# A change to a kernel

A Trainium2 kernel in raw Bass. Each change is traced through the code before it is run; then its result is given, and at the end why.

## The inputs

The reference program's inputs, by name, type and shape:

~~~text
L0_attn_a_x: float32 [2, 1024, 128]
L0_attn_a_wq: float32 [128, 1024]
L0_attn_a_wk: float32 [128, 256]
L0_attn_a_wv: float32 [128, 256]
L0_attn_a_wo: float32 [1024, 128]
L0_attn_b_W_qkv: float32 [128, 3072]
L0_attn_b_W_out: float32 [1024, 128]
L0_ffn_wqkv: float32 [2, 128, 1536]
L0_ffn_q_scale: float32 [2, 64]
L0_ffn_k_scale: float32 [2, 64]
L0_ffn_wo: float32 [2, 512, 128]
L0_ffn_ln_g: float32 [2, 128]
L0_ffn_ln_b: float32 [2, 128]
L0_ffn_w1: float32 [2, 128, 682]
L0_ffn_b1: float32 [2, 682]
L0_ffn_w2: float32 [2, 341, 128]
L0_ffn_b2: float32 [2, 128]
L1_attn_a_w_qkv: float32 [128, 384]
L1_attn_a_b_qkv: float32 [384]
L1_attn_a_w_proj: float32 [128, 128]
L1_attn_a_b_proj: float32 [128]
L1_attn_b_ln1_g: float32 [128]
L1_attn_b_ln1_b: float32 [128]
L1_attn_b_Wqkv: float32 [128, 384]
L1_attn_b_bqkv: float32 [384]
L1_attn_b_Wo: float32 [128, 128]
L1_attn_b_bo: float32 [128]
L1_attn_b_ln2_g: float32 [128]
L1_attn_b_ln2_b: float32 [128]
L1_attn_b_W1: float32 [128, 512]
L1_attn_b_b1: float32 [512]
L1_attn_b_W2: float32 [512, 128]
L1_attn_b_b2: float32 [128]
L1_ffn_gate_w: bfloat16 [32, 128]
L1_ffn_bias: float32 [32]
L1_ffn_W1: bfloat16 [32, 128, 64]
L1_ffn_W3: bfloat16 [32, 128, 64]
L1_ffn_W2: bfloat16 [32, 64, 128]
L1_ffn_sw1: bfloat16 [64, 128]
L1_ffn_sw3: bfloat16 [64, 128]
L1_ffn_sw2: bfloat16 [128, 64]
L2_attn_a_Wq: float32 [128, 128]
L2_attn_a_bq: float32 [128]
L2_attn_a_Wk: float32 [128, 128]
L2_attn_a_bk: float32 [128]
L2_attn_a_Wv: float32 [128, 128]
L2_attn_a_bv: float32 [128]
L2_attn_b_Wq: float32 [128, 128]
L2_attn_b_bq: float32 [128]
L2_attn_b_Wk: float32 [128, 128]
L2_attn_b_bk: float32 [128]
L2_attn_b_Wv: float32 [128, 128]
L2_attn_b_bv: float32 [128]
L2_attn_b_Wo: float32 [128, 128]
L2_attn_b_bo: float32 [128]
L2_ffn_W1: float32 [512, 128]
L2_ffn_b1: float32 [512]
L2_ffn_W2: float32 [128, 512]
L2_ffn_b2: float32 [128]
L2_ffn_scale: float32 []
L3_attn_a_k: float32 [1, 512, 128]
L3_attn_a_v: float32 [1, 512, 128]
L3_attn_a_scale_factor: float32 [1]
L3_attn_a_dropout_p: float32 [1]
L3_attn_b_W_dq: float32 [64, 128]
L3_attn_b_W_uq: float32 [128, 64]
L3_attn_b_W_dkv: float32 [64, 128]
L3_attn_b_W_uk: float32 [128, 64]
L3_attn_b_W_uv: float32 [128, 64]
L3_attn_b_W_o: float32 [128, 128]
L3_ffn_q_node_w: float32 [15, 128]
L3_ffn_q_node_b: float32 [15]
L3_ffn_q_w1: float32 [16, 128, 64]
L3_ffn_q_b1: float32 [16, 64]
L3_ffn_q_w2: float32 [16, 64, 128]
L3_ffn_q_b2: float32 [16, 128]
L3_ffn_k_node_w: float32 [15, 128]
L3_ffn_k_node_b: float32 [15]
L3_ffn_k_w1: float32 [16, 128, 64]
L3_ffn_k_b1: float32 [16, 64]
L3_ffn_k_w2: float32 [16, 64, 128]
L3_ffn_k_b2: float32 [16, 128]
L3_ffn_v_node_w: float32 [15, 128]
L3_ffn_v_node_b: float32 [15]
L3_ffn_v_w1: float32 [16, 128, 64]
L3_ffn_v_b1: float32 [16, 64]
L3_ffn_v_w2: float32 [16, 64, 128]
L3_ffn_v_b2: float32 [16, 128]
~~~

## The kernel

This version passes the check below. Parts that the changes do not touch are left out, as marked.

~~~python
from contextlib import ExitStack, contextmanager
import numpy as np
import concourse.bass as bass
from concourse import mybir
F32 = mybir.dt.float32
BF16 = mybir.dt.bfloat16
ALU = mybir.AluOpType
ACT = mybir.ActivationFunctionType
AX_X = mybir.AxisListType.X
P = 128
S = 1024
NT = S // P
HALF = 512
NH = S // HALF
# ... lines 15 to 18 left out
QPH = HALF // P
# ... lines 20 to 33 left out
        self.QS, self.KS = sb("q_pieces", [P, 4, S], BF16), sb("k_pieces", [P, 4, S], BF16)
        self.T1, self.T2 = sb("turned", [P, S]), sb("squares", [P, S])
# ... lines 36 to 38 left out
        self.coef64 = sb("piece_coefs64", [P, 3])
# ... lines 40 to 49 left out
        self.rest = self.HT[:, 0:2, :]
# ... lines 51 to 81 left out
        self.before = sb("before", [P, P])
# ... lines 83 to 85 left out
        self.first = sb("first_rows", [P, 3, P], BF16)
# ... lines 87 to 89 left out
        self.PS = ctx.enter_context(nc.psum_tensor("psum", [P, 8, HALF], F32))
    def banks(self, first, n=2):
# ... lines 92 to 117 left out
        def _(sp):
            for dst, src in todo:
                sp.dma_start(dst[:], src).then_inc(loaded, 16)
            sp.dma_start(c.H[:, 0:6, :], d["c_masks"]).then_inc(loaded, 16)
            sp.dma_start(c.Y[:, 0:3, :], d["c_first"]).then_inc(loaded, 16)
            sp.dma_start(c.onehot[96:100, :], d["c_ident"][0:4, 0:4]).then_inc(loaded, 16)
        @block.vector
        def _(dve):
            dve.memset(c.ones[:, :], 1.0).then_inc(const_set, 1)
            dve.memset(c.negmax_row[:, :, :], 0.0).then_inc(const_set, 1)
            dve.memset(c.carry[0][:, :], 0.0).then_inc(const_set, 1)
            dve.memset(c.carry[1][:, :], 0.0).then_inc(const_set, 1)
            dve.wait_ge(loaded, 16 * (len(todo) + 3))
            dve.tensor_copy(c.identb[:, :], c.ident[:, :]).then_inc(const_set, 1)
            dve.tensor_copy(c.masks[:, :, :], c.H[:, 0:6, :]).then_inc(const_set, 1)
            dve.tensor_copy(c.first[:, :, :], c.Y[:, 0:3, :]).then_inc(const_set, 1)
# ... lines 134 to 136 left out
        def _(sp):
            sp.dma_start(c.X[:, :, :], one(c.dram["x"], b).rearrange("(t p) d -> p t d", p=P)).then_inc(loaded, 16)
            sp.wait_ge(loaded, 16)
# ... lines 140 to 142 left out
        def _(sp):
            sp.dma_start(one(c.dram["out"], b).rearrange("(t p) d -> p t d", p=P), c.X[:, :, :]).then_inc(stored, 16)
            sp.wait_ge(stored, 16)
# ... lines 146 to 148 left out
        def _(dve):
            dve.tensor_tensor(target[:, :, :], target[:, :, :], part, ALU.add).then_inc(added, 1)
# ... lines 151 to 153 left out
        def _(dve):
            dve.tensor_copy(c.H[:, :, 0:64], src[:, :, 0:64]).then_inc(done, 1)
            dve.memset(c.H[0:1, 0:1, 64:P], 0.0).then_inc(done, 1)
        @block.sync
        def _(sp):
            sp.dma_start(c.H[1:P, :, 64:P], src[0:P - 1, :, 64:P]).then_inc(moved, 16)
            sp.dma_start(c.H[0:1, 1:NT, 64:P], src[P - 1:P, 0:NT - 1, 64:P]).then_inc(moved, 16)
            sp.wait_ge(moved, 32)
def norm_and_turn(c, src, norm=None, gains=None, shift=False):
    with c.stage("ln_loaded", "ln_stats_done", "ln_aggr_done", "ln_root", "ln_rstd_done",
# ... lines 164 to 169 left out
            def _(sp):
                sp.dma_start(c.gcols[:, 0:2], gains).then_inc(loaded, 16)
# ... lines 172 to 188 left out
        def _(pe):
            for t in range(NT):
                if norm is not None:
                    pe.wait_ge(normed, t + 1)
                pe.transpose(tiles[:, t, :], src_t[:, t, :], c.ident[:, :]).then_inc(turned, 1)
        @block.scalar
        def _(act):
# ... lines 196 to 206 left out
            for h in range(NH):
                act.wait_ge(turned, (h + 1) * (NT // NH))
                part = c.XT[:, h * HALF:(h + 1) * HALF]
# ... lines 210 to 232 left out
        def _(dve):
            dve.memset(c.VA[:, :, :], 1.0).then_inc(ones_set, 1)
def project(c, w, heads, bias=None, rope=None, xpos=None):
    turned = rope is not None or xpos is not None
    slots = 5 if turned else 3
    with c.stage("w_loaded", "projected", "rope_one", "rope_two", "rope_sum", "squared", "norm_summed",
# ... lines 239 to 251 left out
        def _(sp):
            sp.dma_start(c.W[:, 0:slots, :], w).then_inc(loaded, 16)
            if bias is not None:
                cols, row = bias
                sp.dma_start(c.bcols[:, 0:slots - 1], cols).then_inc(b_loaded, 16)
                sp.dma_start(c.vbias[:, :], row.partition_broadcast(P)).then_inc(b_loaded, 16)
# ... lines 258 to 326 left out
        def _(act):
            for n, (out, short) in enumerate(outs):
                act.wait_ge(projected, step * (n + 1))
                if xpos is not None:
                    act.wait_ge(one_done, n + 1)
                    if n:
                        act.wait_ge(norm_summed, n)
                        act.wait_ge(v_out, n)
# ... lines 335 to 337 left out
                    act.wait_ge(v_out, n + 1)
# ... lines 339 to 347 left out
            for h in range(heads.n):
                if bias is None:
                    act.activation(v_to(h), v_from(h), ACT.Copy).then_inc(v_out, 1)
def attend(c, heads, out_at):
    units = [(h, half) for h in range(heads.n) for half in range(NH)]
    QPH = HALF // P
    pitch = P // heads.n
    work = []
    for u, (h, half) in enumerate(units):
        for k in range(heads.key_tiles):
            cols = [q - half * QPH for q in range(half * QPH, (half + 1) * QPH)
# ... lines 359 to 361 left out
    first = [min(i for i, x in enumerate(work) if x[0] == u) for u in range(len(units))] + [len(work)]
    RING = QPH + 1
    first_index = {32: 0, 64: 1, 128: 2}[pitch]
    with c.stage("rows_ready", "rows_read", "scores_ready", "probs_ready", "pv_done",
# ... lines 366 to 373 left out
        def _(pe):
# ... lines 375 to 421 left out
            def weighted(n):
# ... lines 423 to 427 left out
                for j in range(lo, hi):
                    bank, col = o_at(j)
# ... lines 430 to 451 left out
        def _(act):
            for n, (u, k, lo, hi) in enumerate(work):
                act.wait_ge(scores_ready, n + 1)
                if n >= 3:
                    act.wait_ge(pv_done, n - 2)
                act.activation(c.probs[:, n % 3, lo * P:hi * P], c.PS[:, 4 + n % 2, lo * P:hi * P], ACT.Exp,
                               scale=heads.scale).then_inc(probs_ready, 1)
        @block.vector
        def _(dve):
# ... lines 461 to 474 left out
            def divide(u):
# ... lines 476 to 484 left out
                if d < P:
                    dve.reciprocal(c.rden[:, :, :], o[:, :, d:d + 1]).then_inc(rden_done, 1)
                    dve.wait_ge(rden_done, u + 1)
                    dve.tensor_tensor(out_at(h, half), o[:, :, 0:d], c.rden[:, :, :].to_broadcast([P, QPH, d]),
                                      ALU.mult).then_inc(out_done, 1)
# ... lines 490 to 502 left out
def project_out(c, target, w, bias=None):
    with c.stage("wo_loaded", "ctx_turned", "ctx_out", "y_ready", "y_added") as \
            (block, loaded, turned, ctx_out, y_ready, y_added):
        @block.sync
        def _(sp):
            sp.dma_start(c.WO[:, :], w).then_inc(loaded, 16)
            if bias is not None:
                sp.dma_start(c.vbias[:, :], bias.partition_broadcast(P)).then_inc(loaded, 16)
        @block.tensor
        def _(pe):
            for t in range(NT):
                pe.transpose(c.tiles(0)[:, t, :], c.CTX[:, t, :], c.ident[:, :]).then_inc(turned, 1)
            pe.wait_ge(loaded, 32 if bias is not None else 16)
            for t in range(NT):
                if t % (NT // NH) == 0:
                    pe.wait_ge(ctx_out, t // (NT // NH) + 1)
                pe.matmul(c.tiles(2)[:, t, :], c.CT[:, t * P:(t + 1) * P], c.WO[:, :],
                          start=True, stop=True).then_inc(y_ready, 1)
        @block.scalar
        def _(act):
            for h in range(NH):
                act.wait_ge(turned, (h + 1) * (NT // NH))
                act.activation(c.CT[:, h * HALF:(h + 1) * HALF], c.PS[:, h, :], ACT.Copy).then_inc(ctx_out, 1)
        @block.vector
        def _(dve):
            if bias is not None:
                dve.wait_ge(loaded, 32)
                dve.tensor_tensor(target[:, :, :], target[:, :, :], c.vbias[:, None, :].to_broadcast([P, NT, P]),
                                  ALU.add).then_inc(y_added, 1)
                dve.wait_ge(y_added, 1)
            for h in range(NH):
                dve.wait_ge(y_ready, (h + 1) * (NT // NH))
                t = slice(h * (NT // NH), (h + 1) * (NT // NH))
                dve.tensor_tensor(target[:, t, :], target[:, t, :], c.tiles(2)[:, t, :], ALU.add).then_inc(y_added, 1)
def head_norms(c, w, scales):
    n_heads = w.shape[-1] // 64
    with c.stage("w_loaded", "scales_loaded", "natural_ready", "square_done", "square_summed", "norm_root", "norm_clip", "norm_inv") as \
# ... lines 540 to 544 left out
        def _(sp):
            sp.dma_start(w_sb, w).then_inc(loaded, 16)
            sp.dma_start(c.gcols[:, :], scales).then_inc(scales_loaded, 16)
            sp.wait_ge(scales_loaded, 16)
        @block.tensor
        def _(pe):
            pe.wait_ge(loaded, 16)
            for t in range(NT):
                if t >= 4:
                    pe.wait_ge(squared, t - 3)
                for h in range(NH):
                    mm = pe.matmul(c.PS[:, 2 * (t % 4) + h, :], c.XT[:, t * P:(t + 1) * P],
                                   w_sb[:, h * HALF:(h + 1) * HALF], start=True, stop=True)
                mm.then_inc(natural, 1)
        @block.scalar
        def _(act):
            for t in range(NT):
                act.wait_ge(natural, t + 1)
                if t >= 2:
                    act.wait_ge(summed, t - 1)
                act.activation(squares[t % 2], c.banks(2 * (t % 4)), ACT.Square).then_inc(squared, 1)
            act.wait_ge(summed, NT)
            act.activation(norms, norms, ACT.Sqrt).then_inc(root, 1)
        @block.vector
        def _(dve):
            for t in range(NT):
                dve.wait_ge(squared, t + 1)
                dve.tensor_reduce(c.gates[:, t, 0:n_heads], squares[t % 2].rearrange("p (h d) -> p h d", d=64),
                                  AX_X, ALU.add).then_inc(summed, 1)
            dve.wait_ge(root, 1)
            dve.tensor_scalar(norms, norms, 1e-12, None, ALU.max).then_inc(clipped, 1)
            dve.wait_ge(clipped, 1)
            dve.reciprocal(norms, norms).then_inc(inverted, 1)
# ... lines 578 to 590 stand in the diff
        self.slots = 4 * self.per_item + 1
        self.sel_rows = None if sel is None else sel.shape[1]
        self.loads = 1 if sel is None else 2
        self.xs = (c.QT[:, 0:HALF], c.QT[:, HALF:S], c.KT[:, 0:HALF])
# ... lines 595 to 600 stand in the diff
    def bank(self, T):
        return (2 + 2 * (T % 2 if self.alone else 0)) if self.turned else 2 + T % 2
    def load(self, sp, pair):
        c = self.c
        sp.dma_start(c.W[:, 0:self.slots, :], one(self.w, pair)).then_inc(self.w_loaded, 16)
        if self.sel is not None:
            sp.dma_start(c.SEL[0:self.sel_rows, :, :], one(self.sel, pair)).then_inc(self.w_loaded, 16)
    def tensor(self, pe, s, kind, t, loaded):
        c, T = self.c, self.PARTS * s + t
        if kind == "part":
            n, h, side, cols = self.item(T)
            if t == 0:
                if loaded:
                    pe.wait_ge(self.w_loaded, 16 * loaded)
                if s:
                    pe.wait_ge(self.v_out, 2 * s)
            elif self.turned and not (self.alone and t == 1):
# ... lines 618 to 620 left out
            if not self.turned and t >= 2:
                pe.wait_ge(self.rest_done, T - 1)
            for x in range(self.per_item):
                mm = pe.matmul(c.PS[:, self.bank(T) + x, :], c.W[:, self.per_item * n + x, :], c.XT[:, cols],
                               start=True, stop=True)
            mm.then_inc(self.projected, 1)
            if self.xpos is not None:
                pe.wait_ge(self.sel_cast, s + 1)
                if T:
                    pe.wait_ge(self.turn_sum, T)
                pe.matmul(c.PS[:, 1, :], c.selb[0:self.sel_rows, n, :], c.gatesT[0:self.sel_rows, cols],
                          start=True, stop=True).then_inc(self.norm_rows, 1)
        elif kind == "values":
            last = self.PARTS * (s + 1)
            pe.wait_ge(self.turn_sum if self.turned else self.rest_done, last)
# ... lines 636 to 638 left out
            mm.then_inc(self.v_ready, 1)
    def scalar(self, act, s, kind, t):
        c, T, last = self.c, self.PARTS * s + t, self.PARTS * (s + 1)
        q_pieces, k_pieces = self.sets[s][0:2]
        if kind == "part":
            n, h, side, cols = self.item(T)
            act.wait_ge(self.turn_sum if self.turned else self.projected, T + 1)
            source = self.xs[T % 3] if self.turned else c.PS[:, self.bank(T), :]
            if side == 0:
                if T >= 2:
                    act.wait_ge(self.rest_done, T - 1)
                act.activation(self.tops[T % 2], source, ACT.Copy, scale=c.coef64[:, 0:1]).then_inc(self.top_done, 1)
            else:
                act.activation(k_pieces[0][:, h, cols], source, ACT.Copy).then_inc(self.top_done, 1)
        if kind == "part" or (kind == "flush" and T == last):
            if t:
                R = T - 1
                n, h, side, cols = self.item(R)
                act.wait_ge(self.rest_done, R + 1)
                dst = q_pieces[0] if side == 0 else k_pieces[1]
                act.activation(dst[:, h, cols], self.xs[R % 3], ACT.Copy).then_inc(self.piece2_done, 1)
        if kind == "values":
            act.wait_ge(self.v_ready, 2 * s + t + 1)
            act.activation(self.values(s)[:, 4 * t:4 * t + 4].rearrange("p t (h w) -> p t h w", h=2)[:, :, :, 0:64],
                           c.PS[:, 2 + t, :].rearrange("p (t h w) -> p t h w", h=2, w=64), ACT.Copy
                           ).then_inc(self.v_out, 1)
    def values(self, s):
        at = 130 * self.sets[s][2]
        return self.c.VA[:, :, at:at + 130]
    def vector(self, dve, s, kind, t, loaded):
# ... lines 669 to 674 stand in the diff
            if s:
                dve.wait_ge(self.norm_rows, first)
            dve.tensor_copy(c.selb[0:self.sel_rows, :, :], c.SEL[0:self.sel_rows, :, :]).then_inc(self.sel_cast, 1)
        if kind == "part" and self.turned:
            n, h, side, cols = self.item(T)
# ... lines 680 to 691 stand in the diff
            else:
                dve.scalar_tensor_tensor(x, straight, c.gcols[:, 2 * side:2 * side + 1], self.xpos[:, 2 * side, cols],
                                         ALU.mult, ALU.mult).then_inc(self.turn_one, 1)
                if T:
                    dve.wait_ge(self.turn_done, T)
# ... lines 697 to 733 stand in the diff
        self.banks = 1 if heads.mode == "window" else 2
        self.uses = uses = []
        for x, (u, p, half, h) in enumerate(units):
            for j in range(QPH):
                lo, hi = heads.sees(half * QPH + j)
                if heads.mode != "window":
                    uses += [(x, j, k, min(QPH, hi - k), (k - lo) // QPH) for k in range(lo, hi, QPH)]
                elif j % 2 == 0:
                    uses.append((x, j, None, None, 0))
            uses.append((x, None, None, None, None))
        self.last = [max(i for i, use in enumerate(uses) if use[0] == x) for x in range(len(units))]
        self.chunks = [max(use[4] or 0 for use in uses if use[0] == x) + 1 for x in range(len(units))]
    def of(self, x):
        return list(range(self.last[x - 1] + 1 if x else 0, self.last[x]))
    def scores(self, pe, i, rows_ready, rows_read):
        c, heads = self.c, self.heads
        x, j, k, count, _ = self.uses[i]
        u, p, half, h = self.units[x]
        q_pieces, k_pieces = self.sets[p][0:2]
# ... lines 753 to 755 left out
        if heads.mode == "window":
            for n, tile in enumerate((q, q + 1)):
                for m, k in enumerate((max(tile - 1, 0), tile)):
                    out = c.PS[:, i % self.banks, (2 * n + m) * P:(2 * n + m + 1) * P]
                    pe.matmul(out, q_pieces[0][:, h, tile * P:(tile + 1) * P],
                              k_pieces[0][:, h, k * P:(k + 1) * P], start=True, stop=False)
# ... lines 762 to 766 left out
        while done < count:
# ... lines 768 to 772 left out
            mm = pe.matmul(out, q_pieces[0][:, h, q * P:(q + 1) * P],
                           k_pieces[0][:, h, (k + done) * P:(k + done + n) * P], start=True, stop=masked is None)
# ... lines 775 to 778 left out
    def turn(self, pe, x, rows_ready, maxima_done):
        c, i, u = self.c, self.last[x], self.units[x][0]
# ... lines 781 to 787 left out
        x, j, _, count, chunk = self.uses[i]
# ... lines 789 to 795 left out
    def combine(self, dve, x, rows_read, maxima_done):
        c, u = self.c, self.units[x][0]
        dve.wait_ge(rows_read, self.last[x])
        dve.tensor_reduce(c.negmax[:, u % 2, :], c.rowmax[:, u % 2, 0, :, 0:self.chunks[x]], AX_X, ALU.max,
                          negate=True).then_inc(maxima_done, 1)
    def keep_row(self, dve, x, rows_ready, rows_read):
        c, i, u = self.c, self.last[x], self.units[x][0]
        dve.wait_ge(rows_ready, i + 1)
        dve.tensor_copy(c.negmax_row[0:1, u % 2, :], c.PS[0:1, i % self.banks, :]).then_inc(rows_read, 1)
def pair_sets(c, order):
# ... lines 806 to 808 left out
    both = (((c.QS[:, 0:2, :], c.QS[:, 2:4, :]), (c.KS[:, 0:2, :], c.KS[:, 2:4, :], c.K3), 0),
            ((second[:, 0:2], second[:, 2:4]), (second[:, 4:6], second[:, 6:8], second_k3), 1))
    return [both[n] for n in order]
def first_pair(c, heads, w, rope, xpos, sel):
    maxima = PairMaxima(c, heads, [(0, 0, 0, 0)], pair_sets(c, (0,)))
    with c.stage("ones_set", "rows_ready", "rows_read", "maxima_done", *PairPrep.SEMS) as \
            (block, ones_set, rows_ready, rows_read, maxima_done, *prep_sems):
        prep = PairPrep(c, w, pair_sets(c, (0,)), rope, xpos, sel, prep_sems, alone=True)
        @block.sync
        def _(sp):
            prep.load(sp, 0)
            sp.wait_ge(prep.v_ready, 2)
            if sel is not None:
                sp.wait_ge(prep.sel_cast, 1)
            prep.load(sp, 1)
            sp.wait_ge(prep.w_loaded, 2 * 16 * prep.loads)
        @block.tensor
# ... lines 826 to 832 stand in the diff
        @block.scalar
        def _(act):
            for kind, t in prep.steps:
# ... lines 836 to 841 stand in the diff
            for kind, t in prep.steps:
                prep.vector(dve, 0, kind, t, prep.loads)
            for i in maxima.of(0):
                maxima.reduce(dve, i, rows_ready, rows_read)
            maxima.combine(dve, 0, rows_read, maxima_done)
            maxima.keep_row(dve, 0, rows_ready, rows_read)
def attend_pairs(c, heads, start, n, more, w, rope=None, xpos=None, sel=None, target=None, wo=None):
# ... lines 849 to 852 left out
    sets = pair_sets(c, [p % 2 for p in range(n + 1)])
    maxima = PairMaxima(c, heads, [(u, *units[u]) for u in range(1, U)] + [(U, n, 0, 0)] * more, sets)
    work = []
    for u, (p, half, h) in enumerate(units):
        for k in range(heads.key_tiles):
            cols = [j for j in range(QPH) if heads.sees(half * QPH + j)[0] <= k < heads.sees(half * QPH + j)[1]]
            if cols:
                work.append((u, k, cols[0], cols[-1] + 1))
    first = [min(i for i, x in enumerate(work) if x[0] == u) for u in range(U)] + [len(work)]
# ... lines 862 to 864 left out
    with c.stage("rows_ready", "rows_read", "maxima_done", "scores_ready", "probs_ready", "pv_done",
# ... lines 866 to 869 left out
        prep = PairPrep(c, w, sets[1:], rope, xpos, sel, prep_sems)
        order = []
        reduced = 0
        def take_rows(upto):
            nonlocal reduced
            while reduced < upto:
                if maxima.uses[reduced][1] is not None:
                    order.append(("reduce", reduced))
                reduced += 1
        for u in range(U):
            count = first[u + 1] - first[u]
            if u % 4 == 0:
                pair, prep_place, projected, turned, shortened = u // 4, 0, 0, 0, 0
                steps = prep.steps if pair < n_prepared else []
# ... lines 884 to 887 left out
            for step in range(first[u], first[u + 1]):
                at = step - first[u]
                order.append(("scores", step))
                for place in range(2):
                    if rows:
                        take_rows(rows[0] + found)
                    if rows and 2 * at + place >= row_start:
                        row_place += 1
                        if row_place <= row_places:
                            while found < row_place * len(rows) // row_places:
                                take_rows(rows[found] + 1 - maxima.banks)
                                order.append(("row_scores", rows[found]))
# ... lines 900 to 934 left out
        def _(sp):
# ... lines 936 to 939 left out
            for s in range(n_loads):
                sp.wait_ge(prep.v_ready, 2 * (s + 1))
                if sel is not None:
                    sp.wait_ge(prep.sel_cast, s + 1)
                prep.load(sp, start + 2 + s)
            sp.wait_ge(prep.w_loaded, 16 * prep.loads * n_loads)
        @block.tensor
        def _(pe):
            def scores(n):
                u, k, lo, hi = work[n]
                p, half, h = units[u]
                q_pieces, k_pieces = sets[p][0:2]
                if n >= 2:
                    pe.wait_ge(probs_ready, n - 1)
                if n == first[u] and u:
                    pe.wait_ge(rows_read, maxima.last[u - 1] + 1)
                out = c.PS[:, 4 + n % 2, lo * P:hi * P]
                q0 = half * HALF
                for i, (qp, kp) in enumerate(((0, 0), (1, 1), (0, 2))):
                    pe.matmul(out, k_pieces[kp][:, h, k * P:(k + 1) * P],
                              q_pieces[qp][:, h, q0 + lo * P:q0 + hi * P], start=i == 0, stop=False)
# ... lines 961 to 1004 left out
                                   start=True, stop=True)
                mm.then_inc(y_ready, 1)
            for kind, x in order:
                if kind == "scores":
                    scores(x)
# ... lines 1010 to 1016 stand in the diff
                elif kind == "weighted":
                    u = work[x][0]
                    if x == first[u] and u % 4 == 0 and u:
                        pe.wait_ge(prep.v_out, 2 * (u // 4))
                    weighted(x)
                elif kind == "project":
                    prep.tensor(pe, *x, prep.loads * x[0])
                elif kind == "turn_context":
                    turn_context(x)
                elif kind == "project_context":
                    project_context(x)
        @block.scalar
        def _(act):
# ... lines 1030 to 1046 left out
            for kind, x in order:
                if kind == "scores":
                    probs(x)
                elif kind == "shorten":
                    if x[1:] == ("values", 0) and x[0]:
                        act.wait_ge(pv_done, first[4 * x[0]])
# ... lines 1053 to 1058 stand in the diff
                p, half, h = units[u]
                dve.wait_ge(pv_done, first[u + 1])
                if u:
                    dve.wait_ge(out_done, u)
                if u >= 4:
                    dve.wait_ge(ctx_turned, u // 2 - 1)
# ... lines 1065 to 1067 left out
                dve.tensor_tensor(c.CTX[:, half * QPH:(half + 1) * QPH, 64 * h:64 * h + 64], o[:, :, 0:64],
                                  c.rden[:, :, :].to_broadcast([P, QPH, 64]), ALU.mult).then_inc(out_done, 1)
            def add_out(e):
                p, half = e // 2, e % 2
                dve.wait_ge(y_ready, e + 1)
                if rows_mode:
                    for h in range(2):
                        at = 64 * h + 32 * half
                        tile = c.X[at:at + 32, bass.ds(start + p, 1), :].rearrange("p z d -> p (z d)")
                        ins = dve.tensor_tensor(tile, tile, c.PS[at:at + 32, 7, 0:P], ALU.add)
# ... lines 1078 to 1081 left out
                part = target[:, half * QPH:(half + 1) * QPH, :]
                dve.tensor_tensor(part, part, c.PS[:, 7, :].rearrange("p (t d) -> p t d", d=P), ALU.add
                                  ).then_inc(y_added, 1)
            for kind, x in order:
                if kind == "reduce":
                    maxima.reduce(dve, x, rows_ready, rows_read)
                elif kind == "combine":
                    maxima.combine(dve, x, rows_read, maxima_done)
                elif kind == "turn_maxima":
                    maxima.keep_row(dve, x, rows_ready, rows_read)
                elif kind == "turn":
                    prep.vector(dve, *x, prep.loads * x[0])
                elif kind == "divide":
                    divide(x)
                elif kind == "add_out":
# ... lines 1097 to 1114 left out
def load_group(c, sp, place, head, loaded):
    q_rows, k_rows = place
    for a in range(3):
# ... lines 1118 to 1121 left out
        k_pieces = c.dram["k_pieces"][bass.ds(head, 4)].rearrange("j c d s -> (c d) j s")
        sp.dma_start(k_rows[24 * a:24 * a + 24, :, :], k_pieces).then_inc(loaded, 16)
    return 12
def project8(c, w, bias, rope):
    turned = rope is not None
# ... lines 1127 to 1132 left out
    with c.stage("w_loaded", "b_loaded", "projected", "turn_one", "turn_two", "whole", "top_done", "rest_done",
# ... lines 1134 to 1138 left out
        def _(sp):
# ... lines 1140 to 1144 left out
            for side in range(2):
                for n in range(3):
                    if n == 0:
                        sp.wait_ge(top_done, side + 1)
                    if n == 1:
                        sp.wait_ge(mid_done, side + 1)
                    if n == 2:
                        sp.wait_ge(pieces_done, side + 1)
# ... lines 1153 to 1174 left out
        def _(dve):
# ... lines 1176 to 1180 left out
            for side in range(2):
# ... lines 1182 to 1184 left out
                if turned:
                    across = c.banks(2 * per_side * side + 2)
                    dve.scalar_tensor_tensor(out, straight, c.bcols[:, 2 * side:2 * side + 1], rope[:, 0, :],
                                             ALU.add, ALU.mult).then_inc(turn_one, 1)
                    if side:
                        dve.wait_ge(whole, side)
                    dve.scalar_tensor_tensor(c.T1[:, :], across, c.bcols[:, 2 * side + 1:2 * side + 2],
                                             rope[:, 1, :], ALU.add, ALU.mult).then_inc(turn_two, 1)
                    dve.wait_ge(turn_one, side + 1)
                    dve.wait_ge(turn_two, side + 1)
                    dve.tensor_tensor(out, out, c.T1[:, :], ALU.add).then_inc(whole, 1)
                elif bias is not None:
                    dve.tensor_scalar(out, straight, c.bcols[:, side:side + 1], None, ALU.add).then_inc(whole, 1)
                else:
                    dve.tensor_copy(out, straight).then_inc(whole, 1)
            for side in range(2):
                out = sides[side][:, :]
                dve.wait_ge(top_done, side + 1)
                dve.tensor_tensor(out, out, pieces[:, side, 0, :], ALU.subtract).then_inc(rest_done, 1)
                dve.wait_ge(mid_done, side + 1)
                dve.tensor_tensor(pieces[:, side, 2, :], out, pieces[:, side, 1, :], ALU.subtract
                                  ).then_inc(pieces_done, 1)
# ... lines 1207 to 1209 left out
            for t in range(NT):
                v_from = c.tiles(v_bank)[:, t, :].rearrange("p (h e) -> p h e", e=8)
                if bias is None:
                    dve.tensor_copy(v[:, t], v_from).then_inc(v_out, 1)
                else:
                    dve.tensor_tensor(v[:, t], v_from, c.vbias[:, :].rearrange("p (h e) -> p h e", e=8), ALU.add
                                      ).then_inc(v_out, 1)
        @block.scalar
        def _(act):
# ... lines 1219 to 1222 left out
            for side in range(2):
                out = sides[side][:, :]
                act.wait_ge(whole, side + 1)
                act.activation(pieces[:, side, 0, :], out, ACT.Copy).then_inc(top_done, 1)
            for side in range(2):
                out = sides[side][:, :]
                act.wait_ge(rest_done, side + 1)
# ... lines 1230 to 1235 left out
class RowMaxima:
    def __init__(self, c, heads, units, sets):
        self.c, self.heads, self.units, self.sets = c, heads, units, sets
# ... lines 1239 to 1245 left out
        self.last = [max(i for i, use in enumerate(uses) if use[0] == x) for x in range(len(units))]
# ... lines 1247 to 1249 left out
    def scores(self, pe, i, rows_ready, rows_read):
# ... lines 1251 to 1257 left out
        bank = 6 + i % 2
# ... lines 1259 to 1269 left out
    def turn(self, pe, x, rows_ready, maxima_done):
# ... lines 1271 to 1296 left out
        def _(pe):
            for i in maxima.of(0):
                maxima.scores(pe, i, rows_ready, rows_read)
            maxima.turn(pe, 0, rows_ready, maxima_done)
        @block.vector
        def _(dve):
            maxima.reduce(dve, 0, rows_ready, rows_read, maxima_done)
def attend_two_groups(c, heads, two):
    sets = q_k_sets(c)
# ... lines 1306 to 1309 left out
    for u, (gg, half) in enumerate(units):
        for k in range(heads.key_tiles):
            cols = [j for j in range(QPH) if heads.sees(half * QPH + j)[0] <= k < heads.sees(half * QPH + j)[1]]
            if cols:
                work.append((u, k, cols[0], cols[-1] + 1))
    first = [min(i for i, x in enumerate(work) if x[0] == u) for u in range(U)] + [len(work)]
    group_v = [b[:, 0:NT * 60].rearrange("p (t w) -> p t w", w=60) for b in (c.T1, c.T2)]
    with c.stage("second_loaded", "first_loaded", "v_copied", "rows_ready", "rows_read", "maxima_done",
# ... lines 1318 to 1321 left out
        def _(sp):
            load_group(c, sp, sets[1], 8 * two + 4, second_loaded)
            sp.wait_ge(scores_ready, 2 * first[2])
            n = load_group(c, sp, sets[0], 8 - 8 * two, first_loaded)
            sp.wait_ge(first_loaded, 16 * n)
        @block.tensor
        def _(pe):
            def scores(n, pair):
# ... lines 1330 to 1337 left out
                for hh in range(2):
                    h = 2 * pair + hh
                    bank = 2 * (m % 2) + hh
# ... lines 1341 to 1442 left out
def mlp(c, target, w1, b1, w2, b2, chunks, gated, batch_weights=False):
    with c.stage("mlp_loaded", "mlp_b_loaded", "up_done", "gelu_done", "hidden_done", "down_done", "mlp_added") as \
            (block, loaded, b_loaded, up, gelu, hidden, down, added):
        n_up = chunks * (2 if gated else 1)
        steps = [(k, h) for k in range(chunks) for h in range(NH)]
        W1, W2 = (c.W1E, c.W2E) if batch_weights else (c.W1, c.W2)
        @block.sync
        def _(sp):
            if not batch_weights:
                sp.dma_start(W1[:, 0:n_up, :], w1).then_inc(loaded, 16)
                sp.dma_start(W2[:, 0:chunks, :], w2).then_inc(loaded, 16)
            sp.dma_start(c.bcols[:, 0:n_up], b1).then_inc(b_loaded, 16)
            sp.dma_start(c.vbias[:, :], b2.partition_broadcast(P)).then_inc(b_loaded, 16)
# ... lines 1456 to 1473 left out
        def _(act):
            act.wait_ge(b_loaded, 32)
            for n, (k, h) in enumerate(steps):
                act.wait_ge(up, n + 1)
                gate = k + chunks * int(gated)
                act.activation(c.HT[:, k, h * HALF:(h + 1) * HALF], c.PS[:, 2 * (n % 3) + int(gated), :],
                               ACT.Gelu, bias=c.bcols[:, gate:gate + 1]).then_inc(gelu, 1)
        @block.vector
        def _(dve):
# ... lines 1483 to 1485 left out
            if gated:
                for n, (k, h) in enumerate(steps):
                    dve.wait_ge(gelu, n + 1)
                    part = c.HT[:, k, h * HALF:(h + 1) * HALF]
# ... lines 1490 to 1496 left out
def experts(c, w, w2, sel, rows, n_pairs, bias=None, add_tokens=None, add_turned=None):
    routed = bias is None
    ups = 2 if routed else 1
    steps = [(i, h) for i in range(n_pairs) for h in range(NH)]
    sel_bf = c.selb
    with c.stage("pair_loaded", "sel_loaded", "w2_loaded", "bias_loaded", "sel_cast", "w2_cast", "pair_up", "pair_act", "pair_gated",
# ... lines 1503 to 1505 left out
        def _(sp):
            sp.dma_start((c.EWB if routed else c.EW)[:, 0:n_pairs, 0:ups, :], w).then_inc(loaded, 16)
            sp.dma_start(c.SEL[0:rows, 0:n_pairs, :], sel).then_inc(sel_loaded, 16)
            sp.dma_start((c.EW2B if routed else c.EW2)[:, 0:n_pairs, :], w2).then_inc(w2_loaded, 16)
            if not routed:
                sp.dma_start(c.bcols[:, 0:n_pairs], bias).then_inc(bias_loaded, 16)
        @block.tensor
        def _(pe):
            def ups_of(n):
                i, h = steps[n]
                cols = slice(h * HALF, (h + 1) * HALF)
# ... lines 1517 to 1551 left out
        def _(act):
            if not routed:
                act.wait_ge(bias_loaded, 16)
            for n, (i, h) in enumerate(steps):
# ... lines 1556 to 1558 left out
                part = c.HT[:, i % 2, h * HALF:(h + 1) * HALF]
# ... lines 1560 to 1564 left out
        def _(dve):
# ... lines 1566 to 1570 left out
            for n, (i, h) in enumerate(steps):
                part = c.HT[:, i % 2, h * HALF:(h + 1) * HALF]
# ... lines 1573 to 1577 left out
            for h in range(NH):
# ... lines 1579 to 1583 left out
                else:
                    cols = slice(h * HALF, (h + 1) * HALF)
# ... lines 1586 to 1591 left out
def turn_gates(c, rows, exact=False, tokens=True):
    n = 1 if exact else 3
    with c.stage("gate_piece", "gates_turned", "gates_out", "x_piece") as (block, piece, turned, out_done, x_piece):
        out = c.banks(0).bitcast(BF16)
        @block.vector
        def _(dve):
# ... lines 1598 to 1610 left out
            if not exact and tokens:
                x1, x2, x3 = (c.QS[:, i, :] for i in range(3))
                rest = c.HT[:, 0, :]
# ... lines 1614 to 1621 left out
        def _(pe):
            pe.wait_ge(piece, 1 if exact else 4)
            for t in range(NT):
                pe.transpose(out[0:n * rows, t * P:(t + 1) * P], c.gate_pieces[:, t, 0:n * rows],
                             c.identb[:, :]).then_inc(turned, 1)
        @block.scalar
        def _(act):
            act.wait_ge(turned, NT)
            act.activation(c.gatesT[0:n * rows, :], out[0:n * rows, 0:S], ACT.Copy).then_inc(out_done, 1)
# ... lines 1631 to 1638 left out
        def _(sp):
            sp.dma_start(c.gate_w[:, :], d["moe_gate"]).then_inc(loaded, 16)
            sp.dma_start(c.ebias[:, :], d["moe_bias"].partition_broadcast(P)).then_inc(loaded, 16)
        @block.gpsimd
        def _(pool):
            pool.wait_ge(loaded, 32)
            pool.tensor_copy(c.W1[:, 0, 0:EXPERTS], c.gate_w[:, :]).then_inc(cast_done, 1)
# ... lines 1646 to 1665 left out
        def _(act):
            act.wait_ge(logits, 1)
            act.activation(score, c.PS[:, 0, 0:NT * EXPERTS].rearrange("p (t e) -> p t e", e=EXPERTS),
                           ACT.Sigmoid).then_inc(sigm, 1)
# ... lines 1670 to 1713 left out
        def _(sp):
            sp.dma_start(c.W1[:, 0, 0:LEAVES - 1], node_w).then_inc(loaded, 16)
            sp.dma_start(c.node_bias[:, :], node_b.partition_broadcast(P)).then_inc(loaded, 16)
        @block.tensor
        def _(pe):
            pe.wait_ge(loaded, 32)
            for t in range(NT):
                out = c.PS[:, 0, t * LEAVES:t * LEAVES + LEAVES - 1]
                mm = pe.matmul(out, c.XT[:, t * P:(t + 1) * P], c.W1[:, 0, 0:LEAVES - 1], start=True, stop=True)
            mm.then_inc(nodes, 1)
# ... lines 1724 to 1752 left out
def leaf_bias(c, b2, turned=None, tokens=None):
# ... lines 1754 to 1756 left out
        def _(sp):
            sp.dma_start(b2s, b2).then_inc(loaded, 16)
# ... lines 1759 to 1770 left out
        def _(dve):
            dve.tensor_copy(c.T1[0:LEAVES, :], c.gatesT[0:LEAVES, :]).then_inc(wide, 1)
        @block.scalar
        def _(act):
            act.wait_ge(done, 1)
            if turned is not None:
                act.activation(turned[:, :], c.banks(0), ACT.Copy).then_inc(out_done, 1)
            else:
                act.activation(tokens, c.tiles(0), ACT.Copy).then_inc(out_done, 1)
# ... lines 1780 to 1782 left out
        def _(act):
            act.activation(c.QB[:, :], c.QT[:, :], ACT.Copy).then_inc(short_q, 1)
        @block.vector
        def _(dve):
            dve.tensor_copy(c.KB[:, 0:keys], c.KT[:, 0:keys]).then_inc(short_k, 1)
# ... lines 1788 to 1824 left out
        def _(sp):
            sp.dma_start(c.W1[:, 0:4, :], d["l2f_w1"]).then_inc(loaded, 16)
            sp.dma_start(c.W2[:, :, :], d["l2f_w2"]).then_inc(loaded, 16)
            sp.dma_start(c.odd[:, 8:9], d["l2f_scale"].partition_broadcast(P)).then_inc(loaded, 16)
        @block.tensor
        def _(pe):
            for j in range(8):
                pe.matmul(c.tiles(0)[:, j, :], c.pick8[:, j, :], c.Y[:, 0, :], start=True, stop=True).then_inc(rows, 1)
# ... lines 1833 to 1863 left out
        def _(sp):
            sp.dma_start(c.W1[:, 0:4, :], d["l3a_k"].rearrange("(t p) d -> p t d", p=P)).then_inc(loaded, 16)
            sp.dma_start(c.VA[:, 0:4, 0:P], d["l3a_v"].rearrange("(t p) d -> p t d", p=P)).then_inc(v_in, 16)
            sp.wait_ge(v_in, 16)
        @block.vector
        def _(dve):
            dve.wait_ge(loaded, 16)
            for t in range(4):
                dve.tensor_scalar(c.W1E[:, t, :], c.W1[:, t, :], c.XT[:, 256 * t:256 * t + 1], None,
                                  ALU.mult).then_inc(k_scaled, 1)
        @block.tensor
        def _(pe):
            for t in range(4):
                pe.wait_ge(k_scaled, t + 1)
                pe.transpose(c.PS[:, 0, t * P:(t + 1) * P], c.W1E[:, t, :], c.ident[:, :]).then_inc(turned, 1)
        @block.scalar
        def _(act):
            act.activation(c.QT[:, :], c.XT[:, :], ACT.Copy).then_inc(k_out, 1)
            act.wait_ge(turned, 4)
            act.activation(c.KT[:, 0:keys], c.PS[:, 0, :], ACT.Copy).then_inc(k_out, 1)
# ... lines 1884 to 1891 left out
    for name, turned in (("q", c.QT), ("k", c.KT), ("v", None)):
# ... lines 1893 to 1910 left out
        def _(sp):
            for dst, src in ((dq, "dq"), (uqT, "uqT"), (dkv, "dkv"), (uk, "uk"), (uv, "uv"), (woT, "woT")):
                sp.dma_start(dst, d[f"l3b_{src}"]).then_inc(loaded, 16)
# ... lines 1914 to 1949 left out
                def _(sp):
                    sp.dma_start(c.wrows, d["l0b_wo"]).then_inc(loaded, 16)
                    sp.wait_ge(loaded, 16)
# ... lines 1953 to 2008 left out
        for item in range(4):
# ... lines 2010 to 2117 left out
def kernel(**inputs):
# ... lines 2119 to 2122 left out
    for name, value in {**layouts({k: np.asarray(v) for k, v in inputs.items()}), **constants()}.items():
        value = np.ascontiguousarray(value)
        arrays[f"in_{name}"] = value
        dram[name] = nc.dram_tensor(f"in_{name}", value.shape, mybir.dt.from_np(value.dtype), kind="ExternalInput").ap()
    dram["q_pieces"] = nc.dram_tensor("q_pieces_by_piece", (3, 16, 8, S), BF16).ap()
    dram["k_pieces"] = nc.dram_tensor("k_pieces_by_head", (16, 3, 8, S), BF16).ap()
    dram["out"] = nc.dram_tensor("out", (2, S, P), F32, kind="ExternalOutput").ap()
    network(nc, dram)
    return _run(nc, [arrays], core_ids=[0]).results[0]["out"]
~~~

## The check

Each version is built for the chip and then run in the instruction-level simulator with its race detector on. The run must end, and the outputs must be finite and agree with the reference within bounds. A version can fail by a data race, a semaphore race, a deadlock, NaN or inf, wrong values, a read of memory that it has not written, or a refusal by the build. The simulator fills memory that was never written with NaN and refuses most reads of bytes that still belong to an earlier tile. The race detector takes semaphore waits and drains, with what follows from them, as order. Queue order serves between TensorE's matmuls and transposes, except in the row-tile case below; on another engine it does not order a compute instruction's write after an earlier compute instruction's read, whatever the distance. It also counts as data races, when nothing orders them, two engines on one PSUM bank and 32-partition quadrant, reads included; two matmuls from different row tiles of one tiling mode into one bank and quadrant; and two Pool instructions in which different Q7 cores both read or both write the same 16 partitions, the cores being counted from each operand's start partition. A wait on an engine's compute instruction covers its earlier compute instructions. Most reads of SBUF or PSUM bytes last written under another tensor's name are refused, padding included.

## Change 1, to the kernel above

~~~diff
--- before.py
+++ after.py
@@ -578,13 +578,13 @@
     turn_gates(c, n_heads, tokens=False)
 class PairPrep:
     SEMS = ("w_loaded", "projected", "turn_one", "turn_two", "turn_done", "turn_sum", "top_done", "rest_done",
-            "piece2_done", "pieces_done", "v_ready", "v_out", "sel_cast", "norm_rows")
+            "piece2_done", "q_done", "k_done", "v_ready", "v_out", "sel_cast", "norm_rows")
     PARTS = 8
     def __init__(self, c, w, sets, rope, xpos, sel, sems, alone=False):
         self.c, self.w, self.sets, self.rope, self.xpos, self.sel = c, w, sets, rope, xpos, sel
         self.alone = alone
         (self.w_loaded, self.projected, self.turn_one, self.turn_two, self.turn_done, self.turn_sum, self.top_done,
-         self.rest_done, self.piece2_done, self.pieces_done, self.v_ready, self.v_out, self.sel_cast,
+         self.rest_done, self.piece2_done, self.q_done, self.k_done, self.v_ready, self.v_out, self.sel_cast,
          self.norm_rows) = sems
         self.turned = rope is not None or xpos is not None
         self.per_item = 2 if self.turned else 1
@@ -595,6 +595,12 @@
         self.tops = (c.QB[:, 0:HALF], c.QB[:, HALF:S])
         self.steps = [("part", t) for t in range(self.PARTS)]
         self.steps += [("flush", self.PARTS), ("values", 0), ("flush", self.PARTS + 1), ("values", 1)]
+    def wait_pieces(self, engine, upto):
+        of_q = sum(self.item(T)[2] == 0 for T in range(upto))
+        if of_q:
+            engine.wait_ge(self.q_done, of_q)
+        if upto > of_q:
+            engine.wait_ge(self.k_done, upto - of_q)
     def item(self, T):
         n = T % self.PARTS // 2
         return n, n // 2, n % 2, slice(T % 2 * HALF, (T % 2 + 1) * HALF)
@@ -669,6 +675,20 @@
         c, T = self.c, self.PARTS * s + t
         q_pieces, k_pieces = self.sets[s][0:2]
         first, last = self.PARTS * s, self.PARTS * (s + 1)
+        def rest(R):
+            if not first <= R < last:
+                return
+            n, h, side, cols = self.item(R)
+            x = self.xs[R % 3]
+            source = x if self.turned else c.PS[:, self.bank(R), :]
+            dve.wait_ge(self.top_done, R + 1)
+            if not self.turned and R >= 3:
+                self.wait_pieces(dve, R - 2)
+            if side == 0:
+                dve.tensor_tensor(x, source, self.tops[R % 2], ALU.subtract).then_inc(self.rest_done, 1)
+            else:
+                dve.scalar_tensor_tensor(x, k_pieces[0][:, h, cols], c.coef64[:, 2:3], source,
+                                         ALU.mult, ALU.add).then_inc(self.rest_done, 1)
         if kind == "part" and t == 0 and self.sel is not None:
             if loaded:
                 dve.wait_ge(self.w_loaded, 16 * loaded)
@@ -680,12 +700,13 @@
             x, straight, across = self.xs[T % 3], c.PS[:, self.bank(T), :], c.PS[:, self.bank(T) + 1, :]
             dve.wait_ge(self.projected, T + 1)
             if T >= 3:
-                dve.wait_ge(self.pieces_done, T - 2)
+                self.wait_pieces(dve, T - 2)
             if self.xpos is None:
                 dve.tensor_tensor(x, straight, self.rope[:, 0, cols], ALU.mult).then_inc(self.turn_one, 1)
                 if T:
                     dve.wait_ge(self.turn_sum, T)
                 dve.tensor_tensor(c.T1[:, 0:HALF], across, self.rope[:, 1, cols], ALU.mult).then_inc(self.turn_two, 1)
+                rest(T - 1)
                 dve.wait_ge(self.turn_one, T + 1)
                 dve.wait_ge(self.turn_two, T + 1)
                 dve.tensor_tensor(x, x, c.T1[:, 0:HALF], ALU.add).then_inc(self.turn_sum, 1)
@@ -697,37 +718,28 @@
                 dve.scalar_tensor_tensor(c.T1[:, 0:HALF], across, c.gcols[:, 2 * side + 1:2 * side + 2],
                                          self.xpos[:, 2 * side + 1, cols], ALU.mult, ALU.mult
                                          ).then_inc(self.turn_two, 1)
+                rest(T - 1)
                 dve.wait_ge(self.turn_one, T + 1)
                 dve.wait_ge(self.turn_two, T + 1)
                 dve.tensor_tensor(x, x, c.T1[:, 0:HALF], ALU.add).then_inc(self.turn_done, 1)
                 dve.wait_ge(self.turn_done, T + 1)
                 dve.wait_ge(self.norm_rows, T + 1)
                 dve.tensor_tensor(x, x, c.PS[:, 1, :], ALU.mult).then_inc(self.turn_sum, 1)
-        if kind == "part" or kind == "flush":
-            R = T - 1
-            if first <= R < last:
-                n, h, side, cols = self.item(R)
-                x = self.xs[R % 3]
-                source = x if self.turned else c.PS[:, self.bank(R), :]
-                dve.wait_ge(self.top_done, R + 1)
-                if not self.turned and R >= 3:
-                    dve.wait_ge(self.pieces_done, R - 2)
-                if side == 0:
-                    dve.tensor_tensor(x, source, self.tops[R % 2], ALU.subtract).then_inc(self.rest_done, 1)
-                else:
-                    dve.scalar_tensor_tensor(x, k_pieces[0][:, h, cols], c.coef64[:, 2:3], source,
-                                             ALU.mult, ALU.add).then_inc(self.rest_done, 1)
-            R = T - 2
-            if first <= R < last:
-                n, h, side, cols = self.item(R)
-                x = self.xs[R % 3]
-                dve.wait_ge(self.piece2_done, R + 1)
-                if side == 0:
-                    dve.scalar_tensor_tensor(q_pieces[1][:, h, cols], q_pieces[0][:, h, cols], c.coef64[:, 1:2], x,
-                                             ALU.mult, ALU.add).then_inc(self.pieces_done, 1)
-                else:
-                    dve.tensor_tensor(k_pieces[2][:, h, cols], x, k_pieces[1][:, h, cols],
-                                      ALU.subtract).then_inc(self.pieces_done, 1)
+        elif kind == "part" or kind == "flush":
+            rest(T - 1)
+        if (kind == "part" or kind == "flush") and first <= T - 2 < last and self.item(T - 2)[2] == 0:
+            n, h, side, cols = self.item(T - 2)
+            dve.wait_ge(self.piece2_done, T - 1)
+            dve.scalar_tensor_tensor(q_pieces[1][:, h, cols], q_pieces[0][:, h, cols], c.coef64[:, 1:2],
+                                     self.xs[(T - 2) % 3], ALU.mult, ALU.add).then_inc(self.q_done, 1)
+    def gpsimd(self, pool, s, kind, t):
+        R, k_pieces = self.PARTS * s + t - 2, self.sets[s][1]
+        if kind in ("part", "flush") and self.PARTS * s <= R < self.PARTS * (s + 1):
+            n, h, side, cols = self.item(R)
+            if side == 1:
+                pool.wait_ge(self.piece2_done, R + 1)
+                pool.tensor_tensor(k_pieces[2][:, h, cols], self.xs[R % 3], k_pieces[1][:, h, cols],
+                                   ALU.subtract).then_inc(self.k_done, 1)
 class PairMaxima:
     def __init__(self, c, heads, units, sets):
         self.c, self.heads, self.units, self.sets = c, heads, units, sets
@@ -826,7 +838,7 @@
         def _(pe):
             for kind, t in prep.steps:
                 prep.tensor(pe, 0, kind, t, prep.loads)
-            pe.wait_ge(prep.pieces_done, prep.PARTS)
+            prep.wait_pieces(pe, prep.PARTS)
             for i in maxima.of(0):
                 maxima.scores(pe, i, rows_ready, rows_read)
             maxima.turn(pe, 0, rows_ready, maxima_done)
@@ -836,6 +848,10 @@
                 if kind == "values":
                     act.wait_ge(ones_set, 1)
                 prep.scalar(act, 0, kind, t)
+        @block.gpsimd
+        def _(pool):
+            for kind, t in prep.steps:
+                prep.gpsimd(pool, 0, kind, t)
         @block.vector
         def _(dve):
             dve.memset(c.VA[:, :, :], 1.0).then_inc(ones_set, 1)
@@ -1010,7 +1026,7 @@
                 elif kind == "row_scores":
                     for p in range(n_prepared):
                         if x == maxima.of(4 * p + 3)[0]:
-                            pe.wait_ge(prep.pieces_done, (p + 1) * prep.PARTS)
+                            prep.wait_pieces(pe, (p + 1) * prep.PARTS)
                     maxima.scores(pe, x, rows_ready, rows_read)
                 elif kind == "turn_maxima":
                     maxima.turn(pe, x, rows_ready, maxima_done)
@@ -1053,6 +1069,11 @@
                     prep.scalar(act, *x)
                 elif kind == "turn_context":
                     context_out(x)
+        @block.gpsimd
+        def _(pool):
+            for kind, x in order:
+                if kind == "turn":
+                    prep.gpsimd(pool, *x)
         @block.vector
         def _(dve):
             def divide(u):
~~~

### Trace

1. Hunks in order.
- `SEMS` and the unpacking: `pieces_done` is replaced by `q_done` and `k_done`, one more semaphore per stage.
- New `wait_pieces(engine, upto)`: waits on `q_done` and `k_done`, counts split by `side`.
- `vector`: local `rest(R)` holds the former `R = T - 1` block (`xs`, `tops`, `k_pieces[0]`, PSUM `bank(R)`, `top_done`, `rest_done`).
- Turned part: `wait_pieces(dve, T - 2)`; in the rope branch `rest(T - 1)` stands after the `turn_two` op.
- xpos branch: the same move. The q half of the `T - 2` block stays on DVE with `q_done`. The k half moves to `gpsimd` (`k_pieces[2]`, `xs[R % 3]`, `k_pieces[1]`, `piece2_done`, `k_done`).
- `first_pair`: PE uses `wait_pieces(pe, 8)`; a gpsimd block is added.
- `attend_pairs`: PE uses `wait_pieces(pe, (p + 1) * 8)`; a gpsimd block walks the "turn" entries of `order`.

2. Counts. `item` gives n = T % 8 // 2 and side = n % 2, so T = 0,1,4,5 are q and T = 2,3,6,7 are k. For upto = 1, 2, 3, 4, 5, 8, 16 the pair (q, k) is (1,0), (2,0), (2,1), (2,2), (3,2), (4,4), (8,8). DVE raises `q_done` at steps T = R + 2 = 2,3,6,7. Pool raises `k_done` at steps 4, 5, flush 8 and flush 9. That is four each per set, and each semaphore has one engine raising it in rising R. With s = 1, flush 8 has T = 16 and R = 14, inside 8..15. Part t = 0 of s = 1 has R = 6, outside, so nothing is counted twice.

3. Which branch calls `rest`? A turned part calls it inside the `if`. An unturned part or any flush reaches the `elif`. The guard `first <= R < last` drops R = -1 at t = 0 and R = 8 at flush 9. `rest_done` still counts 8 per set.

4. Can the moved `rest(T - 1)` wait in a cycle? It waits `top_done >= T`. ACT part T-1 needs `turn_sum >= T`, issued by DVE in step T-1, and for side 0 `rest_done >= T - 2`, issued in step T-2. Both precede the wait in the DVE queue. Before that ACT needs flush and piece2 waits on `rest_done >= T - 1`, from DVE step T-1. Pool at R waits `piece2_done >= R + 1`, raised by ACT in step R+1 after `rest_done >= R + 1`, from DVE step R+1. DVE first waits for that Pool op at step R+3. Example: R = 2, `piece2_done >= 3` comes from ACT step 3; DVE step 5 waits (2,1). The chain runs forward only. In `attend_pairs` the placing of "shorten" and "turn" is left out; ACT step R+1 was already needed by DVE step R+2, and `rest` moves only within its own step, so the printed lines add no edge backwards.

5. Data of the moved `rest`. At T = 3, R = 2 (side 1): it reads `k_pieces[0]` and `xs[2]` and writes `xs[2]`. `xs[2]` was last written by the `turn_sum` op of step 2. ACT waited `turn_sum >= 3` before raising `top_done` to 3, and DVE waits on `top_done >= 3`, so both the read-after-write and ACT's read of `xs[2]` are ordered. Its DVE neighbours touch `xs[0]` and `T1`, other bytes. The next op waits on `turn_one` and `turn_two` as before. `tops[R % 2]` is overwritten by ACT behind `rest_done >= T - 1`, unchanged.

6. Reuse of `xs`. Step T writes `xs[T % 3]`, last read for R = T - 3 by ACT (piece2) and by the final piece op. `wait_pieces(dve, T - 2)` covers items 0..T-3. T = 3 waits `q_done >= 1`. T = 5 waits (2,1), which covers Pool's read of `xs[2]`. Across sets, T = 9 waits upto 7 = (4,3), covering R = 6, and T = 10 waits (4,4), covering R = 7. Both final ops waited on `piece2_done`, so ACT's read is covered through them. Unturned: `rest(5)` writes `xs[2]` after `wait_pieces(dve, 3)` = (2,1). In `rest(4)`, upto 2 needs the q op of step 3, issued before step 5. The slot is free in every case.

7. The Pool op's reads and legality. `k_pieces[1]` is written by ACT's piece2 op for R, and `pool.wait_ge(self.piece2_done, R + 1)` names it. `xs[R % 3]` was written by `rest(R)`, which ACT awaited through `rest_done >= R + 1`. All three operands are SBUF: `xs` are slices of `QT` and `KT` whether turned or not, and PSUM appears only as `source` in `rest`, on DVE. The Trainium skill, "GPSIMD Engine Reference", says this engine has no PSUM access and that its ordinary elementwise path computes in fp32. On mixing an fp32 and a bf16 input there, the Trainium skill does not say, so a refusal cannot be derived. An fp32 subtract gives the same remainder up to the output rounding.

8. Pool against Pool. The same page warns that consecutive Pool instructions do not order the Q7 cores. Every operand is sliced `[:, ...]` from partition 0 over all partitions, so the same core serves the same 16 partitions in each instruction, provided the left-out views in `pair_sets` start at partition 0. Outputs differ by `h` and `cols`: (0, first half), (0, second half), (1, first), (1, second). No Pool op reads another's output.

9. Pool's write against earlier readers of `k_pieces[2]`. With s = 1 the target is `sets[2]`, the buffers of pair 0, read by the score matmuls of pair 0. Pool's write follows `piece2_done`, `rest_done`, `top_done`, then `projected` (directly or through `turn_sum`) of part R of that set. A wait on that matmul covers earlier PE instructions. ACT's write of `k_pieces[0]` in the same set hangs on the same `projected` increment and those scores read it too, so they precede it in PE's queue or through left-out waits. The lines building `order` are left out.

10. What the old waits implied. PE's `pieces_done >= 8` covered all DVE work to flush 9. Now `q_done >= 4` covers R = 5 and `k_done >= 4` covers R = 7. Through `piece2_done >= 8` it also covers `rest(7)` and all ACT piece writes. DVE does nothing for prep after `rest(7)` now. Later `scores` read all three k pieces behind that wait in PE's queue. A removed DVE wait, `piece2_done` for k items, is restored one step later by `k_done`. The next set's ACT overwrite of `k_pieces[1]`, which Pool reads, lies two sets on, behind PE's `wait_pieces` and a later `projected`. In the last set the stage end orders Pool; `stage` is left out.

11. Weighing. No printed line leaves a race, a miscount or a cycle. The riskiest new access is Pool's read of `xs[R % 3]` against DVE's rewrite three steps on, closed by `self.wait_pieces(dve, T - 2)`. The remaining risk lies in the builder's treatment of the Pool operands, the extra semaphore and left-out views. The forecast is a pass.

Verdict before the run: it passes the check (chance of passing: 80 in 100).

### Result

The version passed the check.

## Why change 1 passed

A near version failed with a data race:

~~~text
RaceCondition: Serialization hazard (Pool instruction with Q7 core 0 reading SBUF partitions 64-79 then Pool instruction with Q7 core 4 reading SBUF partitions 64-79): the earlier instruction is Pool instruction #9 and engine Pool is only synchronized with Pool instructions through #7 when the current instruction issues; two Q7 cores both reading, or both writing, the same 16 SBUF partitions at the same time can corrupt data and hang the Pool engine (seen on trn2 hardware). Make the Pool engine wait for the earlier instruction's completion before it issues the current one.
Earlier instruction:
[cut]
~~~

From that version to this one (the hunks that bear on the fault; 7 others are left out):

~~~diff
--- before.py
+++ after.py
@@ -722,18 +728,17 @@
         elif kind == "part" or kind == "flush":
             rest(T - 1)
+        if (kind == "part" or kind == "flush") and first <= T - 2 < last and self.item(T - 2)[2] == 0:
+            n, h, side, cols = self.item(T - 2)
+            dve.wait_ge(self.piece2_done, T - 1)
+            dve.scalar_tensor_tensor(q_pieces[1][:, h, cols], q_pieces[0][:, h, cols], c.coef64[:, 1:2],
+                                     self.xs[(T - 2) % 3], ALU.mult, ALU.add).then_inc(self.q_done, 1)
     def gpsimd(self, pool, s, kind, t):
-        c, R = self.c, self.PARTS * s + t - 2
-        q_pieces, k_pieces = self.sets[s][0:2]
+        R, k_pieces = self.PARTS * s + t - 2, self.sets[s][1]
         if kind in ("part", "flush") and self.PARTS * s <= R < self.PARTS * (s + 1):
             n, h, side, cols = self.item(R)
-            x = self.xs[R % 3]
-            pool.wait_ge(self.piece2_done, R + 1)
-            if side == 0:
-                pool.tensor_copy(q_pieces[1][0:64, h, cols], x[0:64]).then_inc(self.pieces_done, 1)
-                pool.tensor_tensor(q_pieces[1][64:P, h, cols], x[64:P], q_pieces[0][64:P, h, cols],
-                                   ALU.subtract).then_inc(self.pieces_done, 1)
-            else:
-                pool.tensor_tensor(k_pieces[2][:, h, cols], x, k_pieces[1][:, h, cols],
-                                   ALU.subtract).then_inc(self.pieces_done, 2)
+            if side == 1:
+                pool.wait_ge(self.piece2_done, R + 1)
+                pool.tensor_tensor(k_pieces[2][:, h, cols], self.xs[R % 3], k_pieces[1][:, h, cols],
+                                   ALU.subtract).then_inc(self.k_done, 1)
 class PairMaxima:
     def __init__(self, c, heads, units, sets):
~~~

The new Pool work could most easily have broken on the rule in the message: two Pool instructions that nothing orders must not have different Q7 cores both read, or both write, the same 16 partitions. Cores are counted from each operand's start partition. The Trainium skill, "GPSIMD Engine Reference", adds that consecutive Pool instructions are no barrier between cores.

The near version mixed start partitions. In `pool.tensor_tensor(q_pieces[1][64:P, h, cols], x[64:P], ...)` core 0 reads partitions 64-79; in the full-height k subtract core 4 reads them. The pair is likely the `[64:P]` subtract of R = 1 and the k subtract of R = 2. The latter waits `piece2_done >= 3`, which in a turned call follows DVE step 3. That step's wait on `pieces_done` is not printed for the near version; at two counts per item it would be `pieces_done >= 2`. That covers the two instructions of R = 0, not the two of R = 1, which fits "through #7" against #9. The message reports this hazard as seen on trn2.

This version puts the q piece on DVE and leaves `gpsimd` one form, `pool.tensor_tensor(k_pieces[2][:, h, cols], self.xs[R % 3], k_pieces[1][:, h, cols], ...)`, without partition slices, so each core keeps its partitions. With two engines producing pieces, `wait_pieces` counts `q_done` and `k_done` apart and keeps the rewrite of `xs` behind Pool's read. On a chip: not run.

The trace in hindsight. Step 8 decided it, with step 6.

Step 4 is off by one: "piece2 waits on `rest_done >= T - 1`". Before part T-1, ACT's last piece2 in a part step has R = T-3 and waits `rest_done >= T - 2`. No cycle follows.

Step 10's "restored one step later by `k_done`" holds for R = 2 and 3 of a turned set; unturned, R = 2 is awaited in `rest(5)` at step 6, two steps after step 4. DVE awaits R = 6 and 7 by a direct wait on `k_done` only in the next set's parts, and in a stage's last set no printed DVE line waits on `k_done` for them. Step 4's "DVE first waits for that Pool op at step R+3" has the same limits: unturned it is step R+4. Step 7's "PSUM appears only as `source` in `rest`" is too wide, since `straight`, `across` and ACT's `source` also read PSUM; what holds is that no Pool operand is in PSUM.

Steps 4 and 9 rested on the left-out `order`, step 8 on views in `pair_sets`, step 10 on `order` and `stage`. The pass settles, for build and simulator, the Pool operand types, the extra semaphore and those views.

To carry over. When work moves to GpSimd in raw Bass, list the start partition of every operand of Pool instructions that nothing orders (a wait between them that covers only older Pool instructions does not), and check that no 16 partitions are read, or written, by two different cores. When one completion count gains a second producing engine, recount each wait per engine.
